# A change to a kernel

A Trainium2 kernel in raw Bass. Each change is traced through the code before it is run; then its result is given, and at the end why.

## The inputs

From the reference program:

~~~python
kernel_name = 'mk_decoder_postln_d1_seqx_r4_ed4d60'
~~~

The reference program's inputs, by name, type and shape:

~~~text
x: float32 [4, 512, 256]
ctx_1024: float32 [4, 512, 256]
L0_attn_Wq: float32 [256, 256]
L0_attn_Wk: float32 [256, 256]
L0_attn_Wv: float32 [256, 256]
L0_attn_Wo: float32 [256, 256]
L0_attn_gamma: float32 [16]
L0_ffn_weight: float32 [256, 256]
L0_ffn_bias: float32 [256]
~~~

## The kernel

This version passes the check below. Parts that the changes do not touch are left out, as marked.

~~~python
import concourse.bass as bass
from concourse import mybir
from contextlib import ExitStack
F32, F32R, BF16, I16 = mybir.dt.float32, mybir.dt.float32r, mybir.dt.bfloat16, mybir.dt.int16
ALU = mybir.AluOpType
ACT = mybir.ActivationFunctionType
AX = mybir.AxisListType
B, S, E, H = 4, 512, 256, 16
D = E // H
P = 128
T = S // P
C = E // P
HC = H // C
SCALE = D ** -0.5
# ... lines 15 to 22 stand in the diff
QUAD = HC // 2
WAYS = 2
SCORES = 3 * H // WAYS
SLOTS = 8
GROUP = 4
PACK = 1280
KEY_AT = {3: 0, 2: 512, 0: 896, 1: 1024}
CTX_AT = {0: 0, 1: 512, 3: 896, 2: 1024}
def past(n):
    return n + 1
# ... lines 33 to 40 left out
def decoder_layer(nc, x, ctx_in, Wq, Wk, Wv, Wo, gamma, weight, bias, out):
    es = ExitStack()
    with es:
        def sb(name, shape, dt=F32):
            return es.enter_context(nc.sbuf_tensor(name, shape, dt))
        def ps(name, shape):
            return es.enter_context(nc.psum_tensor(name, shape, F32))
        def sem(name):
            return es.enter_context(nc.semaphore(name))
        x_rows = x.rearrange("b (t p) e -> p (b t) e", p=P)
# ... lines 51 to 71 stand in the diff
        cT = sb("cT", [P, C, S])
        piece = sb("piece", [P, 4, 2, S], F32R)
        square = sb("square", [P, 4, S])
        n_piece = sb("n_piece", [P, 2, S], F32R)
        q_stack = sb("q_stack", [P, H // 2, S], F32R)
        k_stack = sb("k_stack", [P, H // 2, S], F32R)
        v_sb = sb("v_sb", [P, T, H, 2 * D])
        e_sb = sb("e_sb", [P, SLOTS, PACK])
        gram = sb("gram", [P, PACK])
        oT = sb("oT", [P, C, S])
        y = sb("y", [P, T, E])
        x1 = sb("x1", [P, T, E])
# ... lines 84 to 94 left out
        x2b = sb("x2b", [P, B * T, E])
# ... lines 96 to 98 left out
        fin = sb("fin", [P, 16])
# ... lines 100 to 102 left out
        s_ps = [ps(f"s_ps{i}", [P, 2 * S]) for i in range(WAYS)]
        z_ps = ps("z_ps", [P, S])
        o_ps = ps("o_ps", [P, S])
        m_ps = [ps(f"m_ps{i}", [P, S]) for i in range(2)]
        gamma_in = sem("gamma_in")
        wq_in = sem("wq_in")
        wk_in = sem("wk_in")
        wv_in = sem("wv_in")
        wo_in = sem("wo_in")
# ... lines 112 to 118 stand in the diff
        norm_ld = [sem(f"norm_ld{c}") for c in range(C)]
        out_st = sem("out_st")
        ones_set = sem("ones_set")
        ones_in = sem("ones_in")
        norm_first = sem("norm_first")
        norm1_first = sem("norm1_first")
        norm_rest_first = sem("norm_rest_first")
        const_pool = sem("const_pool")
        const_step = sem("const_step")
        const_dve = sem("const_dve")
        xT_mm = sem("xT_mm")
# ... lines 130 to 134 left out
        a_mm = sem("a_mm")
        b_mm = sem("b_mm")
        z_mm = sem("z_mm")
        z_half = sem("z_half")
        exp_free = sem("exp_free")
        wo_mm = sem("wo_mm")
        xat_mm = sem("xat_mm")
# ... lines 142 to 146 left out
        squared = sem("squared")
        norm1 = sem("norm1")
        exp_done = sem("exp_done")
        oT_act = sem("oT_act")
        cT_act = sem("cT_act")
        gram_act = sem("gram_act")
        v_act = sem("v_act")
# ... lines 154 to 158 left out
        rest_dve = sem("rest_dve")
        norm_rest = sem("norm_rest")
        clamped = sem("clamped")
        cT_dve = sem("cT_dve")
        added = sem("added")
# ... lines 164 to 188 left out
        first_bank = [s_ps[u // 2][:, u % 2 * S:(u % 2 + 1) * S] for u in range(4)]
        w_raw = {n: e_sb[:, SLOTS - 2:SLOTS, :].rearrange("p a b -> p (a b)")[:, i * C * E:(i + 1) * C * E].rearrange("p (c e) -> p c e", c=C)
                 for i, n in enumerate(("wq", "wk", "wv"))}
# ... lines 192 to 196 left out
        banks = [s_ps[0][:, 0:S], s_ps[0][:, S:2 * S], s_ps[1][:, 0:S], s_ps[1][:, S:2 * S], z_ps[:], o_ps[:], m_ps[0][:], m_ps[1][:]]
# ... lines 198 to 200 left out
            return w.rearrange("p k (c d h) -> p (k c) h d", c=C, d=D)
# ... lines 202 to 208 stand in the diff
            sp.dma_start(wn, weight.rearrange("(c p) n -> p c n", p=P)).then_inc(ffn_in, 16)
            sp.dma_start(bias_bc[:], bias.rearrange("(a h) -> a h", a=1).to_broadcast([P, E])).then_inc(ffn_in, 16)
            sp.dma_start(c_in[:], ctx_rows[:, 0:T, :]).then_inc(c_in_ld, 16)
            sp.wait_ge(ones_set, 1)
# ... lines 213 to 218 left out
            def top_out(pb, u):
                sp.wait_ge(piece1, 4 * pb + u + 1)
                sp.dma_start(piece_dram[cell_of(pb, u)].rearrange("a i p s -> p (a i) s")[:, TOP_AT[u % 2], :],
                             piece[:, u, 0:1, :].bitcast(F32).to_broadcast([P, 2, S])).then_inc(piece_st[u], 16)
            def rest_out(pb, u):
# ... lines 224 to 311 stand in the diff
            sp.wait_ge(out_st, 16 * (B * T // 2))
        @block.tensor
        def _(pe):
            mm, tr = nc.tensor.matmul, nc.tensor.transpose
            def x_transposed(pb, c, close):
                pe.wait_ge(x_in_ld, 16 * (pb + 1))
# ... lines 318 to 335 stand in the diff
                        last = mm(bank[:, 0:S], w[:, k, c * P:(c + 1) * P], a[:, k, :],
                                  start=(n == 0), stop=(n == 3 * C - 1))
                        n += 1
                last.then_inc(proj_mm, 1)
# ... lines 340 to 347 left out
            def norms_first(c):
                pe.wait_ge(squared, 2 * c + 2)
                for side in range(2):
                    at = 64 * c + 32 * side
                    last = mm(o_ps[at:at + 32, :], norm_w[:, c, :], square[:, 2 * c + side, :], start=True, stop=True)
                last.then_inc((norm_first, norm_mm)[c], 1)
# ... lines 354 to 360 stand in the diff
                    for k in range(C):
                        for a, w in ((xT_high, w_high["wv"]), (xT_high, w_low["wv"]), (xT_low, w_high["wv"])):
                            last = mm(m_ps[n][:, (t % 2) * E:(t % 2 + 1) * E], a[:, k, t * P:(t + 1) * P],
                                      w[:, k, :], start=(i == 0), stop=(i == 3 * C - 1))
                            i += 1
                last.then_inc(v_mm, 1)
# ... lines 367 to 381 stand in the diff
                    pe.wait_ge(cT_act, n + 1)
                    pe.wait_ge(cT_dve, n + 1)
                if i == 2:
                    pe.wait_ge(gram_act, 3 * n + 1)
# ... lines 386 to 417 stand in the diff
                    if g == 0:
                        pe.wait_ge(v_act, 2 * b + 2)
                        pe.wait_ge(oT_act, past(2 * b))
                    if g == 2:
                        pe.wait_ge(oT_act, past(2 * b + 1))
                for j in js:
                    w = P * (j + 1)
                    for n in range(GROUP * g, GROUP * g + GROUP):
                        slot, q = n % SLOTS, column(n)
                        last = mm(o_ps[32 * q:32 * q + 32, 0:w], v_sb[:, j, head(n), :], e_sb[:, slot, KEY_AT[j]:KEY_AT[j] + w],
                                  start=(g % 2 == 0 and j == 3), stop=(g % 2 == 1 and j == 0))
                if js[-1] == 0:
                    last.then_inc(exp_free, 1)
            def project_out(b, p, scores):
                if scores:
                    pe.wait_ge(v_act, 2 * b + 3 + p)
                else:
                    pe.wait_ge((x2T_act, x2T_dve)[p], past(b))
                pe.wait_ge(oT_act, past(2 * b + 2))
                for t in (2 * p, 2 * p + 1):
                    for c in range(C):
# ... lines 439 to 452 stand in the diff
                        at = CTX_AT[j] + P * (t - j)
                        last = mm(m_ps[0][:, (t % 2) * E:(t % 2 + 1) * E], gram[:, at:at + P], x1[:, j, :],
                                  start=(j == 0), stop=(j == t))
# ... lines 456 to 525 stand in the diff
                x2_transposed(n - 1, 0, scores)
                x2_transposed(n - 1, 1, scores)
            pe.wait_ge(const_pool, 1)
# ... lines 529 to 541 stand in the diff
                for k in range(C):
                    last = tr(z_ps[:, c * E + k * P:c * E + (k + 1) * P], wn[:, k, c * P:(c + 1) * P], ident[:])
            last.then_inc(wT_mm, 1)
            pe.wait_ge(w_parts, 3)
            values(0, 0, True)
# ... lines 547 to 589 stand in the diff
            period(B - 1, True, False)
            period(B, False, False)
            pe.wait_ge(amax_column, 1)
            pe.wait_ge(ones_row_set, 1)
            tr(banks[5][0:1, 0:P], fin[:, 0:1], ident[:]).then_inc(amax_row, 1)
# ... lines 595 to 615 left out
        def _(act):
            act_fn = nc.scalar.activation
            def x_transposed(pb, c):
# ... lines 619 to 626 stand in the diff
                act.wait_ge(loaded, 16)
                dst, src = (by_depth(w_high[name]), by_head(w_raw[name])) if name != "wv" else (w_high[name][:], w_raw[name])
                act_fn(dst, src, ACT.Copy).then_inc(w_tops, 1)
# ... lines 630 to 636 stand in the diff
            def square_of(pb, u, bank):
                act.wait_ge(norm_mm, pb)
                act_fn(square[:, u, :], bank[:, 0:S], ACT.Square).then_inc(squared, 1)
            def pieces(pb, u, bank):
                piece_1(pb, u, bank)
# ... lines 642 to 665 stand in the diff
                act_fn(oT[:, c, :], o_ps[:], ACT.Copy).then_inc(oT_act, 1)
# ... lines 667 to 679 stand in the diff
                for t in range(2):
                    dst = v_sb[:, 2 * n + t].rearrange("p (a r) (z d) -> p a r z d", r=2, z=2)
                    s = m_ps[n][:, t * E:(t + 1) * E].rearrange("p (a r d) -> p a r d", r=2, d=D)
                    for r in range(2):
                        last = act_fn(dst[:, :, r, r, :], s[:, :, r, :], ACT.Copy)
                last.then_inc(v_act, 1)
            def x2_transposed(b):
                act.wait_ge(x2T_mm, 2 * b + 1)
# ... lines 688 to 748 stand in the diff
            act.wait_ge(const_pool, 2)
# ... lines 750 to 782 stand in the diff
            period(B, False, False)
            act.wait_ge(x2T_act, past(B))
            act.wait_ge(x2T_dve, past(B - 1))
            act.wait_ge(exp_free, 4 * B + 2)
# ... lines 787 to 801 left out
        def _(dve):
            done = [0]
            def link(ins):
                done[0] += 1
                ins.then_inc(step, 1)
                dve.wait_ge(step, done[0])
# ... lines 808 to 810 left out
            def w_rest(name, n):
                dve.wait_ge(w_tops, n)
                if name == "wv":
                    nc.vector.tensor_tensor(w_low[name][:], w_raw[name], w_high[name][:].bitcast(F32), ALU.subtract).then_inc(w_parts, 1)
                else:
                    nc.vector.tensor_tensor(by_depth(w_low[name]), by_head(w_raw[name]), by_depth(w_high[name].bitcast(F32)),
# ... lines 817 to 824 stand in the diff
                dve.wait_ge(norm1, pb + 1)
                nc.vector.tensor_tensor(n_piece[:, 1, :], m_ps[1][:], n_piece[:, 0, :].bitcast(F32), ALU.subtract).then_inc(norm_rest, 1)
            def norm_rests_first(c):
                dve.wait_ge((norm1_first, norm1)[c], 1)
# ... lines 829 to 831 left out
            def clamp(b, h):
                dve.wait_ge(exp_done, SCORES * b + 3 * (h // 2) + 3)
                e = e_sb[:, h % SLOTS, :]
                nc.vector.tensor_scalar(e, e, clamp_hi[:, head(h):head(h) + 1], clamp_lo[:, head(h):head(h) + 1],
                                        ALU.min, ALU.max).then_inc(clamped, 1)
# ... lines 837 to 848 stand in the diff
                last.then_inc(seen, 1)
            def ln_aggr(p):
                for t in range(2):
                    last = nc.vector.bn_aggr(mean_var[:, 2 * p + t, :], stats[:, 2 * p + t, :])
                last.then_inc(seen, 1)
            def ln_var(p):
                nc.vector.tensor_scalar(var_eps[:, 2 * p:2 * p + 2], mean_var[:, 2 * p:2 * p + 2, 1], EPS, None,
# ... lines 856 to 864 stand in the diff
                    return
# ... lines 866 to 886 left out
            def largest(b):
                dve.wait_ge(normed, 8 * b + 8)
                nc.vector.tensor_reduce(amax[:, bass.ds(b, 1)], x2[:], AX.XY, ALU.max,
                                        apply_absolute_value=True).then_inc(amax_dve, 1)
            def period(n, scores, prep):
# ... lines 892 to 908 left out
                if scores:
                    clamp(n, 6)
                if prep:
# ... lines 912 to 965 stand in the diff
            def weight_largest():
                dve.wait_ge(ffn_in, 32)
                nc.vector.tensor_reduce(amax[:, B:B + 1], wn, AX.XY, ALU.max, apply_absolute_value=True).then_inc(amax_dve, 1)
# ... lines 969 to 972 left out
            def quantise_weight():
                dve.wait_ge(amax_all, 1)
                dve.wait_ge(wT_dve, 1)
                scale_of(1, fin[:, 3:4])
                dve.wait_ge(scale_dve, 1)
                near, tmp = (x2T[:, 0, h * S // 2:(h + 1) * S // 2].bitcast(BF16).rearrange("p (c e) -> p c e", c=C) for h in range(2))
                link(nc.vector.tensor_scalar(near, wT, fin[:, 3:4], None, ALU.mult))
# ... lines 980 to 1021 stand in the diff
                period(n, True, True)
# ... lines 1023 to 1176 left out
~~~

## The check

Each version is built for the chip and then run in the instruction-level simulator with its race detector on. The run must end, and the outputs must be finite and agree with the reference within bounds. A version can fail by a data race, a semaphore race, a deadlock, NaN or inf, wrong values, a read of memory that it has not written, or a refusal by the build. The simulator fills memory that was never written with NaN and refuses most reads of bytes that still belong to an earlier tile.

## Change 1, to the kernel above

~~~diff
--- before.py
+++ after.py
@@ -15,8 +15,8 @@
 EPS = 1e-5
 FP8_MAX = 448.0
 BLOCKS = 3
-TOP_AT = (slice(0, 3, 2), slice(0, 2))
-REST_AT = (slice(1, 2), slice(2, 3))
+TOP_AT = (slice(0, 2), slice(0, 3, 2))
+REST_AT = (slice(2, 3), slice(1, 2))
 NORM = BLOCKS * D
 ROWS = NORM + 4
 HALF = P // 2
@@ -51,21 +51,19 @@
         ctx_rows = ctx_in.rearrange("b (t p) e -> p (b t) e", p=P)
         out_rows = out.rearrange("b (t p) e -> p (b t) e", p=P)
         piece_dram = nc.dram_tensor("piece_dram", [B * 2 * C, BLOCKS, P, S], F32).ap()
-        norm_dram = nc.dram_tensor("norm_dram", [B, P, 2, S], F32).ap()
+        norm_dram = nc.dram_tensor("norm_dram", [B, 2, H, 2, S], F32).ap()
         w_low = {n: sb(n + "_low", [P, C, E], F32R) for n in ("wq", "wk", "wv")}
         wo_sb = sb("wo_sb", [P, C, E])
         ident = sb("ident", [P, P])
         gamma_bc = sb("gamma_bc", [P, H])
-        head_of = sb("head_of", [P, 32])
+        head_of = sb("head_of", [P, HC])
         norm_w = sb("norm_w", [P, C, 32])
         q_scale = sb("q_scale", [P, C])
         clamp_lo = sb("clamp_lo", [P, H])
         clamp_hi = sb("clamp_hi", [P, H])
         neg_half = sb("neg_half", [P, T])
         bias_bc = sb("bias_bc", [P, E])
-        x_in = sb("x_in", [P, T, E])
         c_in = sb("c_in", [P, T, E])
-        x_res = sb("x_res", [P, T, E])
         xT_high = sb("xT_high", [P, C, S], F32R)
         xT_low = sb("xT_low", [P, C, S], F32R)
         w_high = {n: sb(n + "_high", [P, C, E], F32R) for n in ("wq", "wk", "wv")}
@@ -112,7 +110,6 @@
         ffn_in = sem("ffn_in")
         x_in_ld = sem("x_in_ld")
         c_in_ld = sem("c_in_ld")
-        x_res_ld = sem("x_res_ld")
         piece_st = [sem(f"piece_st{u}") for u in range(4)]
         norm_st = sem("norm_st")
         stack_ld = [sem(f"stack_ld{c}") for c in range(C)]
@@ -202,7 +199,7 @@
         block = es.enter_context(nc.Block())
         @block.sync
         def _(sp):
-            sp.dma_start(x_in[:], x_rows[:, 0:T, :]).then_inc(x_in_ld, 16)
+            sp.dma_start(x2b[:, 0:T, :], x_rows[:, 0:T, :]).then_inc(x_in_ld, 16)
             sp.dma_start(gamma_bc[:], gamma.rearrange("(a h) -> a h", a=1).to_broadcast([P, H])).then_inc(gamma_in, 16)
             for s in (oT_act, x2T_act, x2T_dve, wo_mm, xat_mm, biased, added):
                 sp.sem_inc(s, past(0))
@@ -224,88 +221,77 @@
                 sp.wait_ge(rest_dve, 4 * pb + u + 1)
                 sp.dma_start(piece_dram[cell_of(pb, u)].rearrange("a i p s -> p (a i) s")[:, REST_AT[u % 2], :],
                              piece[:, u, 1:2, :].bitcast(F32)).then_inc(piece_st[u], 16)
-            def load(pb, u, first):
-                side, c = u % 2, u // 2
+            def load(pb, u, first, heads=slice(0, QUAD)):
+                c = u // 2
                 if not first:
                     sp.wait_ge(a_mm, H * (pb - 1) + HC * (c + 1))
                     sp.wait_ge(z_mm, HC * (pb - 1) + QUAD * (c + 1))
                     sp.wait_ge(b_mm, H * (pb - 1) + HC * (c + 1))
                 sp.wait_ge(piece_st[u], 32 * (pb + 1))
-                stack = (q_stack, k_stack)[side]
+                stack = (k_stack, q_stack)[u % 2]
                 src = piece_dram[cell_of(pb, u)].rearrange("a i (d z h) s -> z (a i d) h s", z=2, h=QUAD)
                 for z in range(2):
-                    sp.dma_start(stack[HALF * z:HALF * z + NORM, c * QUAD:(c + 1) * QUAD, :].bitcast(F32), src[z]).then_inc(stack_ld[c], 16)
-            def norms_out_first():
-                sp.wait_ge(norm1_first, 1)
-                sp.wait_ge(norm_rest_first, 1)
-                sp.dma_start(norm_dram[0:1, 0:HALF].rearrange("a p i s -> p (a i) s"), n_piece[0:HALF].bitcast(F32)).then_inc(norm_st, 16)
-            def norms_out_second():
-                sp.wait_ge(norm1, 1)
-                sp.wait_ge(norm_rest, 1)
-                sp.dma_start(norm_dram[0:1, HALF:P].rearrange("a p i s -> p (a i) s"), n_piece[HALF:P].bitcast(F32)).then_inc(norm_st, 16)
-            def norms_out(pb):
+                    sp.dma_start(stack[HALF * z:HALF * z + NORM, c * QUAD + heads.start:c * QUAD + heads.stop, :].bitcast(F32),
+                                 src[z][:, heads, :]).then_inc(stack_ld[c], 16)
+            def norms_out(pb, c):
                 sp.wait_ge(norm1, pb + 1)
                 sp.wait_ge(norm_rest, pb + 1)
-                sp.dma_start(norm_dram[bass.ds(pb, 1)].rearrange("a p i s -> p (a i) s"), n_piece[:].bitcast(F32)).then_inc(norm_st, 16)
-            def norms_back(pb, c, stored=2):
-                sp.wait_ge(norm_st, 16 * (pb + stored))
-                src = norm_dram[bass.ds(pb, 1)].rearrange("a (c w g) i s -> c w i (a g) s", c=C, w=2)
-                for side, stack in enumerate((q_stack, k_stack)):
+                for w in range(2):
+                    at = 64 * c + 32 * w
+                    sp.dma_start(norm_dram[bass.ds(pb, 1), w, c * HC:(c + 1) * HC].rearrange("a h i s -> (a h) i s"),
+                                 n_piece[at:at + HC].bitcast(F32)).then_inc(norm_st, 16)
+            def norms_back(pb, c, stored=64):
+                sp.wait_ge(norm_st, 64 * pb + stored)
+                src = norm_dram[bass.ds(pb, 1)].rearrange("a w (c z h) i s -> w c z i (a h) s", c=C, z=2)
+                for w, stack in enumerate((k_stack, q_stack)):
                     for z in range(2):
-                        at = HALF * z + NORM + 2 * side
-                        sp.dma_start(stack[at:at + 2, c * QUAD:(c + 1) * QUAD, :].bitcast(F32),
-                                     src[c, side, :, z * QUAD:(z + 1) * QUAD, :]).then_inc(norm_ld[c], 16)
-            def residual(b, first=False):
-                if not first:
-                    sp.wait_ge(added, past(4 * b - 2))
-                sp.dma_start(x_res[:], x_rows[:, bass.ds(T * b, T), :]).then_inc(x_res_ld, 16)
-            def rows_in(n):
-                sp.wait_ge(xT_mm, 2 * n + 2)
-                sp.dma_start(x_in[:], x_rows[:, bass.ds(T * (n + 1), T), :]).then_inc(x_in_ld, 16)
+                        at = HALF * z + NORM + 2 * (1 - w)
+                        sp.dma_start(stack[at:at + 2, c * QUAD:(c + 1) * QUAD, :].bitcast(F32), src[w, c, z]).then_inc(norm_ld[c], 16)
+            def rows_in(b):
+                sp.dma_start(x2b[:, bass.ds(T * b, T), :], x_rows[:, bass.ds(T * b, T), :]).then_inc(x_in_ld, 16)
             def context_in(n):
                 sp.wait_ge(cT_mm, 2 * n)
                 sp.dma_start(c_in[:], ctx_rows[:, bass.ds(T * n, T), :]).then_inc(c_in_ld, 16)
-            def stacks(pb, more=True, second=False):
+            def stacks(pb, more=True):
                 for u in range(2):
                     top_out(pb, u)
                     rest_out(pb, u)
                 load(pb, 0, False)
                 load(pb, 1, False)
-                residual(pb - 1, second)
-                if more:
-                    rows_in(pb)
                 for u in range(2, 4):
                     top_out(pb, u)
                     rest_out(pb, u)
-                norms_out(pb)
+                norms_out(pb, 0)
+                norms_out(pb, 1)
                 norms_back(pb, 0)
                 load(pb, 2, False)
                 load(pb, 3, False)
                 norms_back(pb, 1)
-            rows_in(0)
+                if more:
+                    rows_in(pb + 1)
+            rows_in(1)
             for u in range(2):
                 top_out(0, u)
                 rest_out(0, u)
-            top_out(0, 2)
-            norms_out_first()
-            load(0, 0, True)
-            load(0, 1, True)
-            norms_back(0, 0, 1)
-            rest_out(0, 2)
-            top_out(0, 3)
-            rest_out(0, 3)
-            norms_out_second()
+            load(0, 0, True, slice(0, 1))
+            load(0, 1, True, slice(0, 1))
+            norms_back(0, 0, 32)
+            load(0, 0, True, slice(1, QUAD))
+            load(0, 1, True, slice(1, QUAD))
+            for u in range(2, 4):
+                top_out(0, u)
+                rest_out(0, u)
+            norms_out(0, 1)
             load(0, 2, True)
             load(0, 3, True)
             norms_back(0, 1)
-            stacks(1, second=True)
+            stacks(1)
             with sp.Fori(2, B - 1) as pb:
                 context_in(pb - 1)
                 stacks(pb)
             context_in(B - 2)
             stacks(B - 1, more=False)
             context_in(B - 1)
-            residual(B - 1)
             for n in range(B * T // 2):
                 sp.wait_ge(normed, 8 * B + 2 * (n + 1))
                 sp.dma_start(out_rows[:, 2 * n:2 * n + 2, :], x2b[:, 2 * n:2 * n + 2, :]).then_inc(out_st, 16)
@@ -318,18 +304,18 @@
                 if close:
                     pe.wait_ge(added, past(4 * (pb - 2) + c + 1))
                 elif pb == 1:
-                    pe.wait_ge(gram_act, 2 + c)
+                    pe.wait_ge(gram_act, 3 - c)
                 for t in range(T):
-                    last = tr(m_ps[c][:, t * P:(t + 1) * P], x_in[:, t, c * P:(c + 1) * P], ident[:])
+                    last = tr(m_ps[c][:, t * P:(t + 1) * P], x2b[:, bass.ds(T * pb + t, 1), c * P:(c + 1) * P].rearrange("p a e -> p (a e)"), ident[:])
                 last.then_inc(xT_mm, 1)
-            def project(pb, u, bank):
+            def project(pb, u, bank, alone=False):
                 side, c = u % 2, u // 2
                 if u == 0:
                     pe.wait_ge(x_parts, 2 * pb + 2)
-                elif c == 1 and bank is m_ps[side]:
-                    pe.wait_ge(squared, 4 * pb + side + 1)
-                    pe.wait_ge(rest_dve, 4 * pb + side + 1)
-                name = ("wq", "wk")[side]
+                elif c == 1 and not alone:
+                    pe.wait_ge(squared, 4 * pb + u)
+                    pe.wait_ge(rest_dve, 4 * pb + u)
+                name = ("wk", "wq")[side]
                 n = 0
                 for k in range(C):
                     for w, a in ((w_high[name], xT_high), (w_high[name], xT_low), (w_low[name], xT_high)):
@@ -354,7 +340,7 @@
             def values(pb, n, first=False):
                 if not first:
                     pe.wait_ge(gram_act, 3 * pb)
-                    pe.wait_ge((rest_dve, norm_rest)[n], (4 * pb + 4, pb + 1)[n])
+                    pe.wait_ge((rest_dve, norm_rest)[n], (4 * pb + 1, pb + 1)[n])
                     pe.wait_ge((x2T_act, x2T_dve)[n], past(pb - 1))
                 for t in (2 * n, 2 * n + 1):
                     i = 0
@@ -367,15 +353,15 @@
             def ctx_transposed(n, c, prep, first=False):
                 pe.wait_ge(c_in_ld, 16 * (n + 1))
                 if first:
-                    pe.wait_ge(v_act, 2 - c)
-                elif c == 1:
+                    pe.wait_ge(v_act, c + 1)
+                elif c == 0:
                     pe.wait_ge(added, past(4 * n))
                 elif prep:
                     pe.wait_ge(norm_rest, n + 2)
                 else:
                     pe.wait_ge(added, past(4 * n - 2))
                 for t in range(T):
-                    last = tr(m_ps[1 - c][:, t * P:(t + 1) * P], c_in[:, t, c * P:(c + 1) * P], ident[:])
+                    last = tr(m_ps[c][:, t * P:(t + 1) * P], c_in[:, t, c * P:(c + 1) * P], ident[:])
                 last.then_inc(cT_mm, 1)
             def context_gram(n, i):
                 if i == 0:
@@ -386,32 +372,34 @@
                 for j in ((0,), (1, 3), (2,))[i]:
                     w, at = S - P * j, CTX_AT[j] - i * S
                     for k in range(C):
-                        last = mm(m_ps[1 - i % 2][:, at:at + w], cT[:, k, j * P:(j + 1) * P],
+                        last = mm(m_ps[i % 2][:, at:at + w], cT[:, k, j * P:(j + 1) * P],
                                   cT[:, k, j * P:S], start=(k == 0), stop=(k == C - 1))
                 last.then_inc(gram_mm, 1)
             def product(dst, p, h, j):
                 w, n = P * (j + 1), stacked(2 * p + h)
                 rows = slice(HALF * h, HALF * h + ROWS)
                 return mm(dst, k_stack[rows, n, j * P:(j + 1) * P], q_stack[rows, n, 0:w], start=True, stop=True)
-            def distances_az(b, p, first=False):
+            def distances(b, p, first=False):
                 if p in (0, HC // 2):
                     c = p // (HC // 2)
                     pe.wait_ge(norm_ld[c], 64 * (b + 1))
-                    pe.wait_ge(stack_ld[c], 64 * (b + 1))
-                if not first:
-                    pe.wait_ge(exp_done, SCORES * b + 3 * p - 1)
+                    if first and p == 0:
+                        pe.wait_ge(stack_ld[c], 64)
+                    else:
+                        pe.wait_ge(stack_ld[c], 64 * (b + 1) + 64 * (1 - c))
+                elif first:
+                    pe.wait_ge(stack_ld[0], 128)
+                if not (first and p == 0):
+                    pe.wait_ge(exp_done, SCORES * b + 3 * p)
                 product(z_ps[:, 2 * P:4 * P], p, 1, 1).then_inc(z_half, 1)
                 for h in range(2):
                     product(s_ps[0][:, h * S:(h + 1) * S], p, h, 3).then_inc(a_mm, 1)
-                pe.wait_ge(z_half, HC * b + p + 1)
-                product(z_ps[:, 0:2 * P], p, 0, 1).then_inc(z_mm, 1)
-            def distances_b(b, p, first=False):
-                if not first:
-                    pe.wait_ge(exp_done, SCORES * b + 3 * p)
                 for h in range(2):
                     product(s_ps[1][:, h * S:h * S + 3 * P], p, h, 2)
                 for h in range(2):
                     product(s_ps[1][:, h * S + 3 * P:(h + 1) * S], p, h, 0).then_inc(b_mm, 1)
+                pe.wait_ge(z_half, HC * b + p + 1)
+                product(z_ps[:, 0:2 * P], p, 0, 1).then_inc(z_mm, 1)
             def attend(b, g, js=(3, 2, 1, 0)):
                 if js[0] == 3:
                     pe.wait_ge(masked, H * b + GROUP * (g + 1))
@@ -439,14 +427,14 @@
                         last = mm(m_ps[p][:, (t % 2) * E:(t % 2 + 1) * E], oT[:, c, t * P:(t + 1) * P],
                                   wo_sb[:, c, :], start=(c == 0), stop=(c == C - 1))
                 last.then_inc(wo_mm, 1)
-            def attend_context(b, p, prep):
+            def attend_context(b, p, prep=False):
                 if p == 0:
                     pe.wait_ge(gram_masked, b + 1)
                 if p == 1:
                     pe.wait_ge(added, past(4 * b + 3))
                 elif prep:
-                    pe.wait_ge(squared, 4 * b + 11)
-                    pe.wait_ge(rest_dve, 4 * b + 11)
+                    pe.wait_ge(squared, 4 * b + 9)
+                    pe.wait_ge(rest_dve, 4 * b + 9)
                 for t in (2 * p, 2 * p + 1):
                     pe.wait_ge(normed, 8 * b + t + 1)
                     for j in range(t + 1):
@@ -456,70 +444,54 @@
                 last.then_inc(xat_mm, 1)
             def x2_transposed(b, c, scores):
                 if scores:
-                    pe.wait_ge(gram_act, 3 * b + 5 + c)
+                    pe.wait_ge(gram_act, 3 * b + 6 - c)
                 pe.wait_ge(normed, 8 * b + 8)
                 for t in range(T):
                     last = tr(m_ps[c][:, t * P:(t + 1) * P], x2[:, t, c * P:(c + 1) * P], ident[:])
                 last.then_inc(x2T_mm, 1)
             def period(n, scores, prep):
                 if scores:
-                    distances_az(n, 0)
-                attend(n - 1, 3, (3, 2))
-                if scores:
-                    distances_b(n, 0)
-                attend(n - 1, 3, (1, 0))
+                    distances(n, 0)
+                attend(n - 1, 3)
                 if scores:
                     values(n, 0)
-                    distances_az(n, 1)
+                    distances(n, 1)
                     values(n, 1)
-                    distances_b(n, 1)
                 project_out(n - 1, 0, scores)
                 if scores:
-                    distances_az(n, 2)
+                    distances(n, 2)
                 project_out(n - 1, 1, scores)
-                if scores:
-                    distances_b(n, 2)
                 if prep:
                     x_transposed(n + 1, 0, True)
                     x_transposed(n + 1, 1, True)
                 if scores:
-                    distances_az(n, 3)
-                    attend(n, 0, (3, 2))
-                    distances_b(n, 3)
-                    attend(n, 0, (1, 0))
+                    distances(n, 3)
+                    attend(n, 0)
                 if prep:
                     project(n + 1, 0, m_ps[0])
                 if scores:
-                    distances_az(n, 4)
+                    distances(n, 4)
                 if prep:
                     project(n + 1, 1, m_ps[1])
-                if scores:
-                    distances_b(n, 4)
-                if prep:
-                    project(n + 1, 2, m_ps[0])
-                if scores:
-                    distances_az(n, 5)
-                    attend(n, 1, (3, 2))
-                    distances_b(n, 5)
+                attend_context(n - 1, 0, prep)
+                if scores:
+                    distances(n, 5)
+                    attend(n, 1)
+                if prep:
+                    project(n + 1, 2, m_ps[1])
+                if scores:
+                    distances(n, 6)
+                attend_context(n - 1, 1)
                 if prep:
                     project(n + 1, 3, m_ps[1])
                 if scores:
-                    distances_az(n, 6)
-                    attend(n, 1, (1, 0))
-                attend_context(n - 1, 0, prep)
-                if scores:
-                    distances_b(n, 6)
+                    distances(n, 7)
                 if prep:
                     norms(n + 1)
                 if scores:
-                    distances_az(n, 7)
-                attend_context(n - 1, 1, prep)
-                if scores:
-                    distances_b(n, 7)
                     ctx_transposed(n, 0, prep)
-                    attend(n, 2, (3, 2))
+                    attend(n, 2)
                     ctx_transposed(n, 1, prep)
-                    attend(n, 2, (1, 0))
                     context_gram(n, 0)
                     context_gram(n, 1)
                     context_gram(n, 2)
@@ -529,13 +501,13 @@
             x_transposed(0, 0, False)
             x_transposed(0, 1, False)
             pe.wait_ge(w_parts, 1)
-            project(0, 0, first_bank[0])
+            project(0, 0, first_bank[0], True)
             pe.wait_ge(w_parts, 2)
-            project(0, 1, first_bank[1])
-            project(0, 2, first_bank[2])
+            project(0, 1, first_bank[1], True)
+            project(0, 2, first_bank[2], True)
             pe.wait_ge(const_dve, 1)
             norms_first(0)
-            project(0, 3, first_bank[3])
+            project(0, 3, first_bank[3], True)
             norms_first(1)
             pe.wait_ge(ffn_in, 32)
             for c in range(C):
@@ -547,43 +519,32 @@
             values(0, 1, True)
             ctx_transposed(0, 0, True, True)
             ctx_transposed(0, 1, True, True)
-            context_gram(0, 0)
             pe.wait_ge(ones_in, 64)
             pe.wait_ge(wT_dve, 1)
             pe.wait_ge(norm_rest, 1)
             pe.wait_ge(squared, 4)
             pe.wait_ge(rest_dve, 4)
-            distances_az(0, 0, first=True)
+            distances(0, 0, True)
+            context_gram(0, 0)
+            distances(0, 1, True)
             context_gram(0, 1)
-            distances_b(0, 0, first=True)
             context_gram(0, 2)
-            distances_az(0, 1)
+            distances(0, 2, True)
             x_transposed(1, 0, False)
             x_transposed(1, 1, False)
-            distances_b(0, 1)
-            distances_az(0, 2)
+            distances(0, 3, True)
             project(1, 0, m_ps[0])
-            distances_b(0, 2)
-            attend(0, 0, (3, 2))
-            distances_az(0, 3)
+            attend(0, 0)
+            distances(0, 4, True)
             project(1, 1, m_ps[1])
-            distances_b(0, 3)
-            attend(0, 0, (1, 0))
-            distances_az(0, 4)
-            project(1, 2, m_ps[0])
-            distances_b(0, 4)
-            attend(0, 1, (3, 2))
-            distances_az(0, 5)
+            distances(0, 5, True)
+            project(1, 2, m_ps[1])
+            attend(0, 1)
+            distances(0, 6, True)
             project(1, 3, m_ps[1])
-            distances_b(0, 5)
-            attend(0, 1, (1, 0))
-            distances_az(0, 6)
+            distances(0, 7, True)
             norms(1)
-            distances_b(0, 6)
-            attend(0, 2, (3, 2))
-            distances_az(0, 7)
-            attend(0, 2, (1, 0))
-            distances_b(0, 7)
+            attend(0, 2)
             pe.wait_ge(wo_in, 16)
             with pe.Fori(1, B - 1) as n:
                 period(n, True, True)
@@ -619,8 +580,8 @@
                 act.wait_ge(xT_mm, 2 * pb + c + 1)
                 act.wait_ge(v_mm, 2 * pb)
                 act_fn(xT_high[:, c, :], m_ps[c][:], ACT.Copy).then_inc(xT_act, 1)
+            act.dma_start(w_raw["wk"], Wk.rearrange("(c p) n -> p c n", p=P)).then_inc(wk_in, 16)
             act.dma_start(w_raw["wq"], Wq.rearrange("(c p) n -> p c n", p=P)).then_inc(wq_in, 16)
-            act.dma_start(w_raw["wk"], Wk.rearrange("(c p) n -> p c n", p=P)).then_inc(wk_in, 16)
             act.dma_start(w_raw["wv"], Wv.rearrange("(c p) n -> p c n", p=P)).then_inc(wv_in, 16)
             act.dma_start(wo_sb[:], Wo.rearrange("(c p) n -> p c n", p=P)).then_inc(wo_in, 16)
             def w_top(name, loaded):
@@ -630,7 +591,7 @@
             def piece_1(pb, u, bank):
                 act.wait_ge(proj_mm, 4 * pb + u + 1)
                 act.wait_ge(piece_st[u], 32 * pb)
-                if u % 2 == 0:
+                if u % 2 == 1:
                     act_fn(piece[:, u, 0, :], bank[:, 0:S], ACT.Copy, scale=q_scale[:, u // 2:u // 2 + 1]).then_inc(piece1, 1)
                 else:
                     act_fn(piece[:, u, 0, :], bank[:, 0:S], ACT.Copy).then_inc(piece1, 1)
@@ -642,24 +603,25 @@
                 square_of(pb, u, bank)
             def norm_1(pb):
                 act.wait_ge(norm_mm, pb + 1)
-                act.wait_ge(norm_st, 16 * (pb + 1))
+                act.wait_ge(norm_st, 64 * pb)
                 act_fn(n_piece[:, 0, :], m_ps[1][:], ACT.Copy).then_inc(norm1, 1)
             def norm_1_first(c):
                 act.wait_ge((norm_first, norm_mm)[c], 1)
                 rows = slice(HALF * c, HALF * c + HALF)
                 act_fn(n_piece[rows, 0, :], o_ps[rows, :], ACT.Copy).then_inc((norm1_first, norm1)[c], 1)
-            def exps_az(b, p):
+            def exps(b, p, parts=(0, 1, 2)):
                 slot = 2 * p % SLOTS
-                act.wait_ge(a_mm, H * b + 2 * p + 2)
-                if p % 2 == 0:
-                    act.wait_ge(exp_free, 4 * b + p // 2 + 1)
-                act_fn(e_sb[:, slot:slot + 2, 0:S], s_ps[0][:].rearrange("p (h s) -> p h s", h=2), ACT.Exp).then_inc(exp_done, 1)
-                act.wait_ge(z_mm, HC * b + p + 1)
-                act_fn(e_sb[:, slot:slot + 2, 2 * S:PACK], z_ps[:].rearrange("p (h s) -> p h s", h=2), ACT.Exp).then_inc(exp_done, 1)
-            def exps_b(b, p):
-                slot = 2 * p % SLOTS
-                act.wait_ge(b_mm, H * b + 2 * p + 2)
-                act_fn(e_sb[:, slot:slot + 2, S:2 * S], s_ps[1][:].rearrange("p (h s) -> p h s", h=2), ACT.Exp).then_inc(exp_done, 1)
+                for i in parts:
+                    if i == 0 and p % 2 == 0:
+                        act.wait_ge(exp_free, 4 * b + p // 2 + 1)
+                    if i < 2:
+                        act.wait_ge((a_mm, b_mm)[i], H * b + 2 * p + 2)
+                        act_fn(e_sb[:, slot:slot + 2, i * S:(i + 1) * S], s_ps[i][:].rearrange("p (h s) -> p h s", h=2),
+                               ACT.Exp).then_inc(exp_done, 1)
+                    else:
+                        act.wait_ge(z_mm, HC * b + p + 1)
+                        act_fn(e_sb[:, slot:slot + 2, 2 * S:PACK], z_ps[:].rearrange("p (h s) -> p h s", h=2),
+                               ACT.Exp).then_inc(exp_done, 1)
             def heads_out(b, c):
                 act.wait_ge(exp_free, 4 * b + 2 * c + 4)
                 act.wait_ge(wo_mm, past(2 * b))
@@ -667,13 +629,13 @@
             def ctx_transposed(pb):
                 act.wait_ge(cT_mm, 2 * pb + 1)
                 act.wait_ge(gram_mm, 3 * pb)
-                act_fn(cT[:, 0, :], m_ps[1][:], ACT.Copy).then_inc(cT_act, 1)
+                act_fn(cT[:, 0, :], m_ps[0][:], ACT.Copy).then_inc(cT_act, 1)
             def context_gram(pb, n):
                 if n == 0:
                     act.wait_ge(xat_mm, past(2 * pb))
                 act.wait_ge(gram_mm, 3 * pb + n + 1)
                 a, z = n * S, min(n * S + S, PACK)
-                act_fn(gram[:, a:z], m_ps[1 - n % 2][:, 0:z - a], ACT.Copy).then_inc(gram_act, 1)
+                act_fn(gram[:, a:z], m_ps[n % 2][:, 0:z - a], ACT.Copy).then_inc(gram_act, 1)
             def values(pb, n):
                 act.wait_ge(exp_free, 4 * pb + 2)
                 act.wait_ge(v_mm, 2 * pb + n + 1)
@@ -688,61 +650,57 @@
                 act_fn(x2T[:, 0, bass.ds(S * b, S)], m_ps[0][:], ACT.Copy).then_inc(x2T_act, 1)
             def period(n, scores, prep):
                 if scores:
-                    exps_az(n, 0)
-                    exps_b(n, 0)
+                    exps(n, 0)
                 heads_out(n - 1, 1)
                 if scores:
                     values(n, 0)
-                    exps_az(n, 1)
+                    exps(n, 1)
                     values(n, 1)
-                    exps_b(n, 1)
-                    exps_az(n, 2)
-                    exps_b(n, 2)
+                    exps(n, 2)
                 if prep:
                     x_transposed(n + 1, 0)
                     x_transposed(n + 1, 1)
                 if scores:
-                    exps_az(n, 3)
-                    exps_b(n, 3)
+                    exps(n, 3)
                 if prep:
                     pieces(n + 1, 0, m_ps[0])
                 if scores:
-                    exps_az(n, 4)
+                    exps(n, 4)
                 if prep:
                     pieces(n + 1, 1, m_ps[1])
                 if scores:
-                    exps_b(n, 4)
-                if prep:
-                    pieces(n + 1, 2, m_ps[0])
-                if scores:
-                    exps_az(n, 5)
-                    exps_b(n, 5)
+                    exps(n, 5)
+                if prep:
+                    pieces(n + 1, 2, m_ps[1])
+                if scores:
+                    exps(n, 6)
                 if prep:
                     pieces(n + 1, 3, m_ps[1])
                 if scores:
-                    exps_az(n, 6)
+                    exps(n, 7, (0,))
                 if prep:
                     norm_1(n + 1)
                 if scores:
-                    exps_b(n, 6)
                     heads_out(n, 0)
-                    exps_az(n, 7)
-                    exps_b(n, 7)
+                    exps(n, 7, (1, 2))
                     ctx_transposed(n)
                     context_gram(n, 0)
                     context_gram(n, 1)
                     context_gram(n, 2)
                 x2_transposed(n - 1)
-            w_top("wq", wq_in)
+            w_top("wk", wk_in)
             x_transposed(0, 0)
             x_transposed(0, 1)
-            w_top("wk", wk_in)
+            w_top("wq", wq_in)
             w_top("wv", wv_in)
+            pieces(0, 0, first_bank[0])
             act.wait_ge(const_dve, 1)
-            pieces(0, 0, first_bank[0])
             pieces(0, 1, first_bank[1])
+            norm_1_first(0)
             piece_1(0, 2, first_bank[2])
-            norm_1_first(0)
+            act.wait_ge(norm_rest_first, 1)
+            for w in range(2):
+                act.dma_start(norm_dram[0, w, 0:HC], n_piece[32 * w:32 * w + HC].bitcast(F32)).then_inc(norm_st, 16)
             square_of(0, 2, first_bank[2])
             pieces(0, 3, first_bank[3])
             norm_1_first(1)
@@ -750,33 +708,26 @@
             values(0, 0)
             values(0, 1)
             ctx_transposed(0)
+            exps(0, 0)
             context_gram(0, 0)
-            exps_az(0, 0)
+            exps(0, 1)
             context_gram(0, 1)
-            exps_b(0, 0)
             context_gram(0, 2)
-            exps_az(0, 1)
+            exps(0, 2)
             x_transposed(1, 0)
             x_transposed(1, 1)
-            exps_b(0, 1)
-            exps_az(0, 2)
+            exps(0, 3)
             pieces(1, 0, m_ps[0])
-            exps_b(0, 2)
-            exps_az(0, 3)
+            exps(0, 4)
             pieces(1, 1, m_ps[1])
-            exps_b(0, 3)
-            exps_az(0, 4)
-            pieces(1, 2, m_ps[0])
-            exps_b(0, 4)
-            exps_az(0, 5)
+            exps(0, 5)
+            pieces(1, 2, m_ps[1])
+            exps(0, 6)
             pieces(1, 3, m_ps[1])
-            exps_b(0, 5)
-            exps_az(0, 6)
+            exps(0, 7, (0,))
             norm_1(1)
-            exps_b(0, 6)
             heads_out(0, 0)
-            exps_az(0, 7)
-            exps_b(0, 7)
+            exps(0, 7, (1, 2))
             with act.Fori(1, B - 1) as n:
                 period(n, True, True)
             period(B - 1, True, False)
@@ -817,8 +768,7 @@
                                             ALU.subtract).then_inc(w_parts, 1)
             def rests(pb, u, bank):
                 dve.wait_ge(piece1, 4 * pb + u + 1)
-                scale = q_scale[:, u // 2:u // 2 + 1] if u % 2 == 0 else 1.0
-                dve.wait_ge(squared, 4 * pb + u + 1)
+                scale = q_scale[:, u // 2:u // 2 + 1] if u % 2 == 1 else 1.0
                 nc.vector.scalar_tensor_tensor(piece[:, u, 1, :], bank[:, 0:S], scale, piece[:, u, 0, :].bitcast(F32),
                                                ALU.mult, ALU.subtract).then_inc(rest_dve, 1)
             def norm_rests(pb):
@@ -837,12 +787,13 @@
             def ctx_transposed(pb):
                 dve.wait_ge(cT_mm, 2 * pb + 2)
                 dve.wait_ge(gram_mm, 3 * pb)
-                nc.vector.tensor_copy(cT[:, 1, :], m_ps[0][:]).then_inc(cT_dve, 1)
-            def ln_add(b, n, p, mm_done, res):
-                dve.wait_ge(mm_done, past(2 * b + p + 1))
+                nc.vector.tensor_copy(cT[:, 1, :], m_ps[1][:]).then_inc(cT_dve, 1)
+            def ln_add(b, n, p):
+                dve.wait_ge((wo_mm, xat_mm)[n], past(2 * b + p + 1))
+                res = x1[:, 2 * p:2 * p + 2, :] if n else x2b[:, bass.ds(T * b + 2 * p, 2), :]
                 rows = y[:, 2 * p:2 * p + 2, :]
                 nc.vector.tensor_tensor(rows, m_ps[p * (1 - n)][:].rearrange("p (t e) -> p t e", e=E),
-                                        res[:, 2 * p:2 * p + 2, :], ALU.add).then_inc(added, 1)
+                                        res, ALU.add).then_inc(added, 1)
             def ln_stats(p, rows):
                 for t in range(2):
                     last = nc.vector.bn_stats(stats[:, 2 * p + t, :], rows[:, t, :])
@@ -856,9 +807,7 @@
                                         ALU.add).then_inc(var_ready, 1)
             def ln_sums(b, n, p):
                 k = 4 * b + 2 * n
-                if n == 0:
-                    dve.wait_ge(x_res_ld, 16 * (b + 1))
-                ln_add(b, n, p, (wo_mm, xat_mm)[n], (x_res, x1)[n])
+                ln_add(b, n, p)
                 dve.wait_ge(added, past(k + p + 1))
                 if p == 0:
                     ln_stats(0, y[:, 0:2, :])
@@ -912,54 +861,56 @@
                     rests(n + 1, 0, m_ps[0])
                 if scores:
                     clamp(n, 7)
+                    clamp(n, 8)
                 if prep:
                     rests(n + 1, 1, m_ps[1])
-                if scores:
-                    clamp(n, 8)
-                if prep:
-                    rests(n + 1, 2, m_ps[0])
+                ln_sums(n - 1, 1, 0)
                 if scores:
                     clamp(n, 9)
                     clamp(n, 10)
-                if prep:
-                    rests(n + 1, 3, m_ps[1])
-                ln_sums(n - 1, 1, 0)
-                if scores:
                     clamp(n, 11)
                 if prep:
-                    norm_rests(n + 1)
+                    rests(n + 1, 2, m_ps[1])
                 if scores:
                     clamp(n, 12)
                     clamp(n, 13)
+                if prep:
+                    rests(n + 1, 3, m_ps[1])
                 ln_sums(n - 1, 1, 1)
+                if prep:
+                    norm_rests(n + 1)
                 if scores:
                     clamp(n, 14)
+                    clamp(n, 15)
                     ctx_transposed(n)
-                    clamp(n, 15)
                 ln_out(n - 1, 1, 0)
                 ln_out(n - 1, 1, 1)
-                largest(n - 1)
-                if scores:
+                if scores:
+                    largest(n - 1)
                     x2_transposed(n - 1)
+                else:
+                    largest(n - 1)
             def quantise(src, scale, near, tmp, t):
                 link(nc.vector.tensor_scalar(tmp.bitcast(I16), near.bitcast(I16), 0x7F80, None, ALU.bitwise_and))
                 link(nc.vector.tensor_scalar(tmp, tmp, 2.0 ** -6, 1.5 * 2.0 ** 20, ALU.max, ALU.mult))
                 for c in range(C):
                     last = nc.vector.scalar_tensor_tensor(t[:, c], src[:, c], scale, tmp[:, c], ALU.mult, ALU.add)
                 return last
-            dve.wait_ge(gamma_in, 16)
             dve.wait_ge(const_pool, 1)
             link(nc.vector.tensor_reduce(head_of[:, 0:HC], ident[:].rearrange("p (d h) -> p h d", h=HC), AX.X, ALU.add))
-            link(nc.vector.tensor_scalar(fin[:, 0:H], gamma_bc[:], 0.0, None, ALU.is_lt))
-            link(nc.vector.tensor_scalar(clamp_lo[:], fin[:, 0:H], 1.0, None, ALU.mult))
-            link(nc.vector.tensor_scalar(clamp_hi[:], fin[:, 0:H], 3.0e38, 3.0e38, ALU.mult, ALU.mult))
-            link(nc.vector.tensor_scalar(clamp_hi[:], clamp_hi[:], 1.0, None, ALU.add))
             link(nc.vector.memset(norm_w[:], 0.0))
-            for c in range(C):
-                link(nc.vector.scalar_tensor_tensor(norm_w[:, c, 0:HC], gamma_bc[:, c * HC:(c + 1) * HC], -SCALE, head_of[:, 0:HC],
-                                                    ALU.mult, ALU.mult))
-                link(nc.vector.tensor_reduce(q_scale[:, c:c + 1], norm_w[:, c, :], AX.X, ALU.add))
-            nc.vector.tensor_scalar(q_scale[:], q_scale[:], -2.0, None, ALU.mult).then_inc(const_dve, 1)
+            def norm_weights():
+                dve.wait_ge(gamma_in, 16)
+                for c in range(C):
+                    link(nc.vector.scalar_tensor_tensor(norm_w[:, c, 0:HC], gamma_bc[:, c * HC:(c + 1) * HC], -SCALE, head_of[:, 0:HC],
+                                                        ALU.mult, ALU.mult))
+                    link(nc.vector.tensor_reduce(q_scale[:, c:c + 1], norm_w[:, c, :], AX.X, ALU.add))
+                nc.vector.tensor_scalar(q_scale[:], q_scale[:], -2.0, None, ALU.mult).then_inc(const_dve, 1)
+            def clamp_bounds():
+                link(nc.vector.tensor_scalar(fin[:, 0:H], gamma_bc[:], 0.0, None, ALU.is_lt))
+                link(nc.vector.tensor_scalar(clamp_lo[:], fin[:, 0:H], 1.0, None, ALU.mult))
+                link(nc.vector.tensor_scalar(clamp_hi[:], fin[:, 0:H], 3.0e38, 3.0e38, ALU.mult, ALU.mult))
+                link(nc.vector.tensor_scalar(clamp_hi[:], clamp_hi[:], 1.0, None, ALU.add))
             def weight_transposed():
                 dve.wait_ge(wT_mm, 1)
                 nc.vector.tensor_copy(wT.rearrange("p c e -> p (c e)"), z_ps[:]).then_inc(wT_dve, 1)
@@ -980,42 +931,44 @@
                 t = x2T[:, 1, 0:S].rearrange("p (c e) -> p c e", c=C)
                 link(quantise(wT, fin[:, 3:4], near, tmp, t))
                 nc.vector.tensor_tensor(wqT[:], t, tmp, ALU.subtract).then_inc(quant, 1)
-            w_rest("wq", 1)
+            w_rest("wk", 1)
             x_split(0, 0)
             x_split(0, 1)
-            w_rest("wk", 2)
+            w_rest("wq", 2)
+            norm_weights()
             rests(0, 0, first_bank[0])
             rests(0, 1, first_bank[1])
+            w_rest("wv", 3)
             norm_rests_first(0)
-            w_rest("wv", 3)
             rests(0, 2, first_bank[2])
             rests(0, 3, first_bank[3])
             norm_rests_first(1)
+            weight_transposed()
+            clamp_bounds()
             weight_largest()
-            weight_transposed()
             ctx_transposed(0)
             quantise_weight()
             clamp(0, 0)
             clamp(0, 1)
+            clamp(0, 2)
+            clamp(0, 3)
             x_split(1, 0)
             x_split(1, 1)
-            clamp(0, 2)
-            clamp(0, 3)
-            rests(1, 0, m_ps[0])
             clamp(0, 4)
             clamp(0, 5)
+            clamp(0, 6)
+            rests(1, 0, m_ps[0])
+            clamp(0, 7)
+            clamp(0, 8)
             rests(1, 1, m_ps[1])
-            clamp(0, 6)
-            clamp(0, 7)
-            rests(1, 2, m_ps[0])
-            clamp(0, 8)
             clamp(0, 9)
+            clamp(0, 10)
+            rests(1, 2, m_ps[1])
+            clamp(0, 11)
+            clamp(0, 12)
             rests(1, 3, m_ps[1])
-            clamp(0, 10)
-            clamp(0, 11)
+            clamp(0, 13)
             norm_rests(1)
-            clamp(0, 12)
-            clamp(0, 13)
             clamp(0, 14)
             clamp(0, 15)
             with dve.Fori(1, B - 1) as n:
~~~

### Trace

1. Inventory, in diff order.
- `TOP_AT`/`REST_AT` swap entries.
- `norm_dram` becomes `[B, 2, H, 2, S]`; `head_of` shrinks to `HC` columns; `x_in`, `x_res` and `x_res_ld` go.
- SP: x rows land in `x2b`; loads swap k and q; block 0's first loads split by heads; norms go out per c and w; `rows_in` loses its `xT_mm` wait.
- PE: `distances_az`/`distances_b` merge; the m_ps rotation changes; transposes read `x2b`.
- ACT: `exps` runs a, b, z; k weights come first; two norm stores issue from ACT.
- DVE: `rests` loses `dve.wait_ge(squared, ...)`; `ln_add` reads `x2b`; constants split into `norm_weights` and `clamp_bounds`.

2. Does the k/q swap keep the products? u even is k with tops at blocks 0,1 and rest at 2; u odd is q with tops at 0,2 and rest at 1. The blocks give top·top, top·rest, rest·top, as before. `q_scale` follows `u % 2 == 1` in both `piece_1` and `rests`, and `stack = (k_stack, q_stack)[u % 2]` agrees.

3. Do norm rows land correctly? `at = 64 * c + 32 * w` picks 8 rows, written to heads c*HC..c*HC+7. Back, `NORM + 2 * (1 - w)` puts q (w=1) at NORM+0 and k at NORM+2, as the old `side` did. Shapes are (i, 4 heads, S) on both sides.

4. Norm store counts. Block 0: ACT issues two DMAs (32), and SP waits 32 before `norms_out(0, 1)` adds 32, total 64. Later blocks add four of 16 before waiting `64 * pb + 64`. `norm_1` waits `64 * pb`. Consistent. The ACT DMA reads `n_piece` after `norm_rest_first`, whose DVE producer waited for `norm1_first`, so both halves have landed.

5. Is `x2b` safe as x storage? Each batch has its own T rows. `ln_add` reads row group b after `wo_mm`, downstream of the PE transposes that waited on `x_in_ld`; the output overwrites those rows only later. `x2b[:, bass.ds(T * pb + t, 1), ...]` stays in B*T = 16. The aliases in lines 192 to 196 are left out.

6. Is `x_in_ld` still exact? SP issues rows 0 with +16; then, after unrelated waits, `rows_in(1)` issues another +16 with no `xT_mm` wait. PE waits `16 * (pb + 1)` = 16 for block 0. Unless lines 213 to 218 impose an order, both can be in flight. The Trainium skill's DMA page says completion is not FIFO per issuing engine and that two in-flight DMAs on one semaphore can satisfy a wait early. Open in principle: increments of DMA two may help meet 16. Later trips are ordered: `rows_in(2)` follows `piece1` of block 1, hence the 32 wait.

7. The split load has the same form. `load(0, 0, True, slice(0, 1))` and its pair add 64 to `stack_ld[0]`, and the `slice(1, QUAD)` pair adds another 64. Between them SP's only new wait is for `norm_st` 32. PE's `pe.wait_ge(stack_ld[0], 64)` can thus see increments of the second four. Whether the detector treats one queue as ordered is not shown. The totals are right: 128 for p=1, then `64 * (b + 1) + 64` for c=0; c=1 stays at `64 * (b + 1)`.

8. Scores. PE for p waits `SCORES * b + 3 * p`; with b=0, p=1 that is 3, all three exps of pair 0. z's right half comes first, and `z_half` fences the left half's write into the same bank. ACT p=4 needs `exp_free` 3, given by `attend(0, 0)`, which PE issues before `distances(0, 4)`. Last pair: `exps(n, 7, (0,))`, then `norm_1`; PE issues all of `distances(n, 7)` before `norms`, so there is no cycle.

9. m_ps rotation. `x_transposed(1, c)` waits `3 - c`: gram 2 is in bank 0 (needs 3), gram 1 in bank 1 (needs 2). For b=n-1, `attend_context` p=0 waits squared `4 * b + 9` = 4(n+1)+1, covering u=0 in m_ps[0]. `project(n+1, 2)` waits for two squares and rests before overwriting m_ps[1], and u=3 for three. `ctx_transposed` c=0 waits `past(4 * n)`, covering the last context add. The PE overwrites are fenced.

10. Constants. `norm_weights` signals `const_dve`; ACT waits on it before `pieces(0, 1, ...)`, and DVE's `rests(0, 1)` waits for the `piece1` that follows it, so `q_scale` is complete. `clamp_bounds` is linked and precedes `clamp(0, 0)`.

11. What did the removed `squared` wait order? `pieces` runs `piece_1`, a Copy of `bank[:, 0:S]` that increments `piece1`, then `square_of`, an ACT Square reading the same `bank[:, 0:S]`. `rests` now waits only `piece1 >= 4 * pb + u + 1`, then DVE reads that bank with `scalar_tensor_tensor`. For pb=0, u=0 both are released by the first Copy: ACT goes straight to Square on `first_bank[0]` while DVE reads it over all 128 partitions.

12. Does another wait close this? `square_of` waits `norm_mm >= pb`, met before this block's norms. DVE's neighbours for u=0 are `norm_weights` and `rests`, neither waiting on `squared`. For pb=1, u=0, `rests(1, 0, m_ps[0])` follows clamp 6 and then only `piece1` 5. PE waits for both readers before overwriting, but that does not order the readers with each other. The Trainium skill's PSUM page counts a ScalarE read with a VectorE read of one bank and quadrant as a collision, returning mostly wrong data. Nothing printed orders the two; the suspicion stands.

13. How often? It recurs for every u of every block. At pb=0, u=2, Square is further delayed by the ACT wait for `norm_rest_first`, so DVE may come first, but still unordered.

14. Weighing. No deadlock or wrong index was found. The strongest fault is the ACT and DVE access to one PSUM bank in `square_of` and `rests`, unordered in every block, starting with `first_bank[0]`. Next are the shared DMA semaphores `x_in_ld` at 16 and `stack_ld[0]` at 64, which would count as semaphore races if the queue gives no order. A pass would require read against read to be tolerated and one queue to be treated as ordered. The forecast is a PSUM bank conflict.

Verdict before the run: it fails with a data race (chance of passing: 33 in 100).

### Result

The version was refused by the build.

~~~text
AssertionError: a register-held lhsT / LDWEIGHTS address is not supported with float32 operands
  line 299, in decoder_layer: @block.tensor
  line 550, in _: period(n, True, True)
  line 465, in period: x_transposed(n + 1, 0, True)
  line 309, in x_transposed: last = tr(m_ps[c][:, t * P:(t + 1) * P], x2b[:, bass.ds(T * pb + t, 1), c * P:(c + 1) * P].rearrange("p a e -> p (a e)"), ident[:])
~~~

## Trying a fix

The build refuses a float32 `lhsT` whose address is held in a register. The message's last line is `tr(m_ps[c][...], x2b[:, bass.ds(T * pb + t, 1), ...], ident[:])`, reached from `x_transposed(n + 1, 0, True)` inside `period(n, True, True)`. There `n` is the counter of `pe.Fori(1, B - 1)`, so `T * pb + t` is known only at run time. The data operand of `tr` is the stationary one. The old source `x_in[:, t, ...]` had a fixed address; the change put `x2b` in its place. The calls before the loop, with block numbers 0 and 1, were accepted by the same line. The repair must give that operand a fixed address. A restored `x_in` would give up reading `x2b`. With B = 4 the loop has only the trips 1 and 2, so a Python loop supplies fixed addresses and keeps the shared storage. No other printed stationary operand depends on `n`.

~~~diff
--- before.py
+++ after.py
@@ -547,5 +547,5 @@
             attend(0, 2)
             pe.wait_ge(wo_in, 16)
-            with pe.Fori(1, B - 1) as n:
+            for n in range(1, B - 1):
                 period(n, True, True)
             period(B - 1, True, False)
~~~

Blocks 2 and 3 are then transposed from fixed slices of `x2b`, in the same order and with the same absolute counts, so the refusal goes. The other engines keep their own loops. Faults that the build hid remain possible: `rows_in(1)` can help PE's wait for `x_in_ld` 16, the split loads share `stack_ld[0]` at 64, and `square_of` and `rests` read one bank unordered. These weigh heavily against a pass. Chance of passing: 30 in 100.

The patched version failed with a semaphore race.

~~~text
SemaphoreRace: SP (I-69) increments semaphore 106:x_in_ld from 16 to 32 and is not ordered after PE (I-328)'s wait for it >= 16, which can be met by SP (I-52) (incremented it to 16) and also by this update: on hardware the wait may pass after either.
~~~

### A second try, on top of the first

The first cure held: the build passed, and a fault that the refusal had hidden now shows, the one step 6 suspected. The first SP load (I-52) brings `x_in_ld` to 16, and `rows_in(1)` (I-69) brings it to 32. PE (I-328) waits for 16, and nothing orders the second load after that wait or after the first load's completion. The change dropped the `xT_mm` wait from `rows_in`. A wait for `16 * b` before load b supplies the order and frees no buffer early. Step 7's split load makes the same slip: PE waits for `stack_ld[0]` 64 while four more loads raise it to 128. SP must wait for 64 before them. Step 11's dropped `squared` wait is also restored, because ACT and DVE otherwise read one PSUM bank together, a collision by the Trainium skill's PSUM page.

~~~diff
--- before.py
+++ after.py
@@ -249,4 +249,5 @@
                         sp.dma_start(stack[at:at + 2, c * QUAD:(c + 1) * QUAD, :].bitcast(F32), src[w, c, z]).then_inc(norm_ld[c], 16)
             def rows_in(b):
+                sp.wait_ge(x_in_ld, 16 * b)
                 sp.dma_start(x2b[:, bass.ds(T * b, T), :], x_rows[:, bass.ds(T * b, T), :]).then_inc(x_in_ld, 16)
             def context_in(n):
@@ -277,4 +278,5 @@
             load(0, 1, True, slice(0, 1))
             norms_back(0, 0, 32)
+            sp.wait_ge(stack_ld[0], 64)
             load(0, 0, True, slice(1, QUAD))
             load(0, 1, True, slice(1, QUAD))
@@ -770,4 +772,5 @@
                 dve.wait_ge(piece1, 4 * pb + u + 1)
                 scale = q_scale[:, u // 2:u // 2 + 1] if u % 2 == 1 else 1.0
+                dve.wait_ge(squared, 4 * pb + u + 1)
                 nc.vector.scalar_tensor_tensor(piece[:, u, 1, :], bank[:, 0:S], scale, piece[:, u, 0, :].bitcast(F32),
                                                ALU.mult, ALU.subtract).then_inc(rest_dve, 1)
~~~

Both SP waits are met by loads that SP issued before them, so each later increment follows the ones PE counted, and no cycle arises. The `squared` wait is also free of a cycle: at block 0, u = 2, ACT needs `norm_rest_first`, which DVE raises earlier. The totals 128 and `64 * (b + 1) + 64` stay. What remains is a left-out user of `x2b` or of the new m_ps order, so a pass is likely but not sure. Chance of passing: 76 in 100.

The patched version passed the check.

The run confirms fixed addresses plus the added waits as a set, not each wait alone; it was not run on a chip. The semaphore faults are cured with more order than needed: SP now holds `rows_in(1)` and the second split loads until the loads before them land, where separate semaphores would keep that overlap. The wait in `rows_in(2)` adds no order, since `piece1` already orders it. The `squared` wait is not spare order: it keeps apart two readers of one PSUM bank that may not overlap on the chip, though no run reported its absence. PE's rolled loop is gone too.

## Why change 1 failed

A transpose is `in.T @ identity`, so the data operand is the float32 lhsT and needs an address fixed at build time. The old `x_in` slice had one in every block.

An increment that a wait did not count, but that could help meet it, must be ordered after the wait or after the increments it counted. The old `xT_mm` wait in `rows_in` gave that order.

The trace in hindsight. Step 5 went wrong by omission. Of the transpose's operand it tested only that the row of `x2b` stays below 16, and took an index in bounds for a legal operand. The printed `pe.Fori(1, B - 1)`, the call `x_transposed(n + 1, 0, True)` and the F32 default of `sb` were enough to ask whether TensorE's builder takes such an address. Step 14 carried the omission on by listing conditions for a pass without it. Its forecast of a PSUM bank conflict, and the verdict of a data race, did not come about.

The first try's run bears out step 6, which found the early `rows_in(1)`; step 14 ranked it below the bank conflict. Steps 7, 11 and 12 stay untested: no run reported them, and the last patch added their waits before a run could. The recounts in steps 4, 8 and 9 hold.

To carry over. When a change moves a float32 transpose or matmul from a fixed staging buffer to a slice indexed by a `Fori` variable, check whether the stationary operand's address becomes register-held, because the build refuses that. When a change drops the wait before a refill, check that the refill's increment cannot meet an earlier load's wait.
